# A change to a kernel

A Trainium2 kernel in Tile for eight cores. Each change is traced through the code before it is run; then its result is given, and at the end why.

## The reference

~~~python
import numpy as np
import jax
import jax.numpy as jnp
def _softmax(x, axis=-1):
    return jax.nn.softmax(x, axis=axis)
def _gelu(x):
    return jax.nn.gelu(x, approximate=True)
def _silu(x):
    return jax.nn.silu(x)
def _sigmoid(x):
    return jax.nn.sigmoid(x)
def _layernorm(x, axis=-1, eps=1e-05):
    m = jnp.mean(x, axis=axis, keepdims=True)
    v = jnp.var(x, axis=axis, keepdims=True)
    return (x - m) / jnp.sqrt(v + eps)
def _scatter_add(tgt, idx, src, axis=0):
    return tgt.at[idx].add(src)
def _segment_sum(src, seg, n):
    return jax.ops.segment_sum(src, seg, n)
kernel_name = 'mk_xattn_seq_d1_seqx_r8_24beea'
def setup_float32(seed: int=0):
    np.random.seed(seed)
    _w = jnp.asarray
    def _rec_inputs():
        import jax
        import jax.numpy as jnp
        _rk = jax.random.key(0)
        x = -0.000719 + 1.001 * jax.random.normal(jax.random.fold_in(_rk, 1), (4, 256, 160), jnp.float32)
        _lenS = 256 - jax.random.randint(jax.random.fold_in(_rk, 7), (4,), 0, max(1, 256 // 4) + 1, jnp.int32)
        _lenS2 = 1601 - jax.random.randint(jax.random.fold_in(_rk, 8), (4,), 0, max(1, 1601 // 4) + 1, jnp.int32)
        _ctx_2048P = jax.random.normal(jax.random.fold_in(_rk, 11), (4, 16, 256), jnp.float32)
        _ctx_2048c = jax.random.dirichlet(jax.random.fold_in(_rk, 511), 0.3 * jnp.ones((16,), jnp.float32), (4, 1601))
        _ctx_2048t = jnp.einsum('bsk,bkd->bsd', _ctx_2048c, _ctx_2048P)
        _ctx_2048t = _ctx_2048t * jax.lax.rsqrt(jnp.mean(jnp.square(_ctx_2048t)) + 1e-12) * 0.953939
        ctx_2048 = 0.00257118 + 0.99863 * (_ctx_2048t + 0.3 * jax.random.normal(jax.random.fold_in(_rk, 611), (4, 1601, 256), jnp.float32))
        fside_S_0 = jax.random.uniform(jax.random.fold_in(_rk, 12), (256,), jnp.float32, 0.0, 0.999706)
        return (x, ctx_2048, fside_S_0)
    x, ctx_2048, fside_S_0 = _rec_inputs()
    def _L0_xattn_setup():
        import jax, jax.numpy as jnp
        import numpy as np
        HEADS = 20
        NUM_TOKENS = 4
        IP_SCALE = 1.0
        SEM_SCALE = 0.5
        RESCALE = 1.0
        EPS = 1e-12
        def _l2norm(x, axis=-1):
            n = jnp.sqrt(jnp.sum(x * x, axis=axis, keepdims=True))
            return x / jnp.maximum(n, EPS)
        key = jax.random.key(0)
        ks = jax.random.split(key, 10)
        B, S, C = (2, 128, 160)
        T, E = (81, 256)
        inp = {'hidden_states': jax.random.normal(ks[0], (B, S, C), jnp.float32), 'encoder_hidden_states': jax.random.normal(ks[1], (B, T, E), jnp.float32), 'spatial_mask': jax.random.uniform(ks[2], (S,), jnp.float32), 'W_q': jax.random.normal(ks[3], (C, C), jnp.float32) * C ** (-0.5), 'W_k': jax.random.normal(ks[4], (E, C), jnp.float32) * E ** (-0.5), 'W_v': jax.random.normal(ks[5], (E, C), jnp.float32) * E ** (-0.5), 'W_k_ip': jax.random.normal(ks[6], (E, C), jnp.float32) * E ** (-0.5), 'W_v_ip': jax.random.normal(ks[7], (E, C), jnp.float32) * E ** (-0.5), 'W_out': jax.random.normal(ks[8], (C, C), jnp.float32) * C ** (-0.5), 'b_out': jnp.zeros((C,), jnp.float32)}
        return inp
    _L0_xattn_all = _L0_xattn_setup()
    _L0_xattn_in = {k: v for k, v in _L0_xattn_all.items() if k in ('W_q', 'W_k', 'W_v', 'W_k_ip', 'W_v_ip', 'W_out', 'b_out')}
    del _L0_xattn_all
    return {'x': x, 'ctx_2048': ctx_2048, 'fside_S_0': fside_S_0, 'L0_xattn_W_q': _L0_xattn_in['W_q'], 'L0_xattn_W_k': _L0_xattn_in['W_k'], 'L0_xattn_W_v': _L0_xattn_in['W_v'], 'L0_xattn_W_k_ip': _L0_xattn_in['W_k_ip'], 'L0_xattn_W_v_ip': _L0_xattn_in['W_v_ip'], 'L0_xattn_W_out': _L0_xattn_in['W_out'], 'L0_xattn_b_out': _L0_xattn_in['b_out']}
def reference_float32(x, ctx_2048, fside_S_0, L0_xattn_W_q, L0_xattn_W_k, L0_xattn_W_v, L0_xattn_W_k_ip, L0_xattn_W_v_ip, L0_xattn_W_out, L0_xattn_b_out):
    import jax
    import jax.numpy as jnp
    def _L0_xattn_ref(hidden_states, encoder_hidden_states, spatial_mask, W_q, W_k, W_v, W_k_ip, W_v_ip, W_out, b_out):
        import jax, jax.numpy as jnp
        import numpy as np
        HEADS = 20
        NUM_TOKENS = 4
        IP_SCALE = 1.0
        SEM_SCALE = 0.5
        RESCALE = 1.0
        EPS = 1e-12
        def _l2norm(x, axis=-1):
            n = jnp.sqrt(jnp.sum(x * x, axis=axis, keepdims=True))
            return x / jnp.maximum(n, EPS)
        B, S, C = hidden_states.shape
        H = HEADS
        Dh = C // H
        attn_scale = Dh ** (-0.5)
        residual = hidden_states
        text_ehs = encoder_hidden_states[:, :-NUM_TOKENS]
        ip_ehs = encoder_hidden_states[:, -NUM_TOKENS:]
        def heads(x):
            return x.reshape(B, -1, H, Dh).transpose(0, 2, 1, 3)
        q = heads(hidden_states @ W_q)
        k_t = heads(text_ehs @ W_k)
        v_t = heads(text_ehs @ W_v)
        scores_t = jnp.einsum('bhsd,bhtd->bhst', q, k_t) * attn_scale
        probs_t = jax.nn.softmax(scores_t, axis=-1)
        text_out = jnp.einsum('bhst,bhtd->bhsd', probs_t, v_t)
        text_out = text_out.transpose(0, 2, 1, 3).reshape(B, S, C)
        k_ip = heads(ip_ehs @ W_k_ip)
        v_ip = heads(ip_ehs @ W_v_ip)
        attn_scores = jnp.einsum('bhsd,bhnd->bhsn', q, k_ip) * attn_scale
        qsem = jnp.einsum('bhst,bte->bhse', probs_t, text_ehs)
        qsem = _l2norm(qsem)
        ip_n = _l2norm(ip_ehs)
        sem = jnp.einsum('bhse,bne->bhsn', qsem, ip_n)
        sem = jax.lax.stop_gradient(sem)
        fused = attn_scores + SEM_SCALE * sem
        probs_ip = jax.nn.softmax(fused, axis=-1)
        probs_ip = probs_ip * spatial_mask[None, None, :, None]
        ip_out = jnp.einsum('bhsn,bhnd->bhsd', probs_ip, v_ip)
        ip_out = ip_out.transpose(0, 2, 1, 3).reshape(B, S, C)
        out = text_out + IP_SCALE * ip_out
        out = out @ W_out + b_out
        out = out + residual
        return out / RESCALE
    x = _L0_xattn_ref(x, ctx_2048, fside_S_0, L0_xattn_W_q, L0_xattn_W_k, L0_xattn_W_v, L0_xattn_W_k_ip, L0_xattn_W_v_ip, L0_xattn_W_out, L0_xattn_b_out)
    return x
_drawn_inputs = setup_float32
def setup_float32(seed=0):
    import zlib
    import numpy as np
    out = dict(_drawn_inputs(seed))
    spreads = {'L0_xattn_b_out': (0.0, 0.1)}
    factors = {}
    for name, (base, spread) in spreads.items():
        noise = np.random.default_rng([zlib.crc32(name.encode()), seed]).standard_normal(out[name].shape)
        drawn = base * np.exp(spread * noise) if base else spread * noise
        out[name] = jnp.asarray(drawn.astype(out[name].dtype))
    for name, factor in factors.items():
        out[name] = (out[name] * factor).astype(out[name].dtype)
    return out
def setup_inputs():
    return {k: jnp.asarray(v).astype(jnp.bfloat16) for k, v in setup_float32(0).items()}
def reference(**inputs):
    out = reference_float32(**{k: v.astype(jnp.float32) for k, v in inputs.items()})
    return jax.tree.map(lambda v: v.astype(jnp.bfloat16), out)
~~~

## The kernel

This version passes the check below.

~~~python
import numpy as np
import concourse.bass as bass
import concourse.tile as tile
from concourse import mybir
from concourse.libnrt import PhysicalAddress, get_dma_mask_from_physical, logical_to_physical_core_id
BF = mybir.dt.bfloat16
F32 = mybir.dt.float32
AF = mybir.ActivationFunctionType
OP = mybir.AluOpType
AX = mybir.AxisListType
NG, NJ = 5, 3
NQ = 3
W = 280
UW = 269
SCALE = 8.0 ** -0.5
LN_SCALE = float(2.0 ** 20)
LIMIT = 60.0
def input_shard_spec():
    b = ("core_a", "core_b")
    return {"x": (b, None, None), "ctx_2048": (b, None, None),
            "L0_xattn_W_q": (None, "hbm"), "L0_xattn_W_k": (None, "hbm"), "L0_xattn_W_v": (None, "hbm"),
            "L0_xattn_W_k_ip": (None, "hbm"), "L0_xattn_W_v_ip": (None, "hbm"), "L0_xattn_W_out": ("hbm", None)}
def kernel(tc, ins, outs):
    nc = tc.nc
    out = outs[0]
    x, ctx, fs = ins["x"], ins["ctx_2048"], ins["fside_S_0"]
    wq, wk, wv = ins["L0_xattn_W_q"], ins["L0_xattn_W_k"], ins["L0_xattn_W_v"]
    wki, wvi = ins["L0_xattn_W_k_ip"], ins["L0_xattn_W_v_ip"]
    wo, bo = ins["L0_xattn_W_out"], ins["L0_xattn_b_out"]
    from contextlib import ExitStack
    with ExitStack() as es:
        sb = es.enter_context(tc.tile_pool(name="sb", bufs=1))
        wk_pool = es.enter_context(tc.tile_pool(name="wkp", bufs=2))
        ps = es.enter_context(tc.tile_pool(name="ps", bufs=1, space=bass.MemoryType.PSUM))
        vcopy, acopy, pcopy = nc.vector.tensor_copy, nc.scalar.copy, nc.gpsimd.tensor_copy
        def bank(shape, dt=F32, name="bk", tag="ub"):
            return ps.tile(shape, dt, name=name, tag=tag, bufs=2)
        EC = [sb.tile([128, 12, W], BF, name=f"EC{c}") for c in range(2)]
        main = ctx[0, 0:1536, :].rearrange("(p c) e -> p c e", c=12)
        eye = sb.tile([128, 128], BF, name="eye")
        m16 = sb.tile([128, 4, 4], F32, name="m16")
        maskt = sb.tile([128, 4], F32, name="maskt")
        MK = sb.tile([128, 4, 128], BF, name="MK")
        xt = sb.tile([128, 2, 160], BF, name="xt")
        WQ = sb.tile([80, 176], BF, name="WQ")
        WK = sb.tile([128, 176], BF, name="WK")
        WVI = sb.tile([128, 2, 84], BF, name="WVI")
        WKI = sb.tile([128, 176], BF, name="WKI")
        WVP = sb.tile([128, 2, 80], BF, name="WVP")
        WOT = sb.tile([80, 160], BF, name="WOT")
        WW = sb.tile([120, 160], BF, name="WW")
        m80 = sb.tile([80, 10], F32, name="m80")
        eyeh = sb.tile([128, 128], BF, name="eyeh")
        fsb = sb.tile([128, 2], BF, name="fsb")
        bob = sb.tile([1, 160], BF, name="bob")
        tl = sb.tile([65, 256], BF, name="tl")
        ET5 = sb.tile([128, 5, W], BF, name="ET5")
        warm = sb.tile([128, 512], BF, name="warm")
        ones = sb.tile([128, 128], BF, name="ones")
        one1 = sb.tile([1, 64], BF, name="one1")
        ET_ = mybir.EngineType
        order = es.enter_context(ExitStack())
        order.enter_context(tc.manual_schedule(engines={ET_.PE, ET_.Activation, ET_.DVE, ET_.Pool}))
        nc.scalar.preload_act_table_set("natural_log_exp_and_others")
        nc.vector.memset(warm[:], 0.0)
        nc.vector.memset(eye[:], 1.0)
        nc.vector.memset(m16[:], 1.0)
        nc.gpsimd.affine_select(eye[:], eye[:], [[-1, 128]], OP.is_equal, 0.0, base=0, channel_multiplier=1)
        nc.gpsimd.affine_select(m16[:], m16[:], [[-8, 4], [-32, 4]], OP.is_ge, 0.0, base=0, channel_multiplier=1)
        nc.gpsimd.affine_select(m16[:], m16[:], [[8, 4], [32, 4]], OP.is_ge, 0.0, base=7, channel_multiplier=-1)
        nc.vector.tensor_reduce(maskt[:], m16[:], AX.X, OP.add)
        vcopy(MK[:], maskt[:].unsqueeze(2).to_broadcast([128, 4, 128]))
        nc.sync.dma_start(out=EC[0][:, 0:4, 8:264], in_=main[:, 0:4, :])
        def rows(ap, k):
            return ap.rearrange("(i b k) c -> k i b c", b=2, k=2)[k]
        x0 = x[0, :, :]
        nc.scalar.dma_start(out=xt[0:64], in_=rows(x0, 0))
        nc.gpsimd.dma_start(out=tl[:], in_=ctx[0, 1536:1601, :])
        nc.sync.dma_start(out=xt[64:128], in_=rows(x0, 1))
        nc.scalar.dma_start(out=WK[:, 0:160], in_=wk[:, :].rearrange("(p a) c -> p (a c)", a=2))
        nc.sync.dma_start(out=WQ[:, 0:160], in_=wq[:, :].rearrange("(p a) c -> p (a c)", a=2))
        nc.sync.dma_start(out=EC[0][:, 4:8, 8:264], in_=main[:, 4:8, :])
        nc.scalar.dma_start(out=WVI[:, :, 0:80], in_=wv[:, :].rearrange("(p a) c -> p a c", a=2))
        nc.sync.dma_start(out=EC[0][:, 8:12, 8:264], in_=main[:, 8:12, :])
        for j in range(2):
            nc.sync.dma_start(out=ET5[64 * j:64 * j + 64, :, 8:264],
                              in_=ctx[0, 1536:1600, :].unsqueeze(1).to_broadcast([64, 5, 256]))
        nc.sync.dma_start(out=EC[1][:, :, 8:264], in_=main[:, :, :])
        for k in range(2):
            nc.sync.dma_start(out=fsb[64 * k:64 * k + 64], in_=fs[:].rearrange("(i b k) -> k i b", b=2, k=2)[k])
        nc.sync.dma_start(out=bob[:], in_=bo[:].rearrange("(a c) -> a c", a=1))
        nc.sync.dma_start(out=WKI[:, 0:160], in_=wki[:, :].rearrange("(p a) c -> p (a c)", a=2))
        nc.sync.dma_start(out=WVP[:], in_=wvi[:, :].rearrange("(p a) c -> p a c", a=2))
        nc.sync.dma_start(out=WOT[:], in_=wo[:, :])
        nc.sync.dma_start(out=WW[40:120, :], in_=wo[:, :])
        nc.vector.memset(WQ[:, 160:176], 0.0)
        nc.vector.memset(WK[:, 160:176], 0.0)
        nc.gpsimd.memset(WKI[:, 160:176], 0.0)
        for c in range(2):
            nc.gpsimd.memset(EC[c][:, :, 264:265], 1.0)
        nc.gpsimd.memset(ET5[:, :, 264:265], 1.0)
        nc.gpsimd.memset(ones[:], 4.0)
        nc.gpsimd.memset(one1[:], 0.5)
        nc.gpsimd.memset(m80[:], 1.0)
        nc.gpsimd.affine_select(m80[:], m80[:], [[-8, 10]], OP.is_ge, 0.0, base=0, channel_multiplier=1)
        nc.gpsimd.affine_select(m80[:], m80[:], [[8, 10]], OP.is_ge, 0.0, base=7, channel_multiplier=-1)
        nc.gpsimd.tensor_scalar(eyeh[:], eye[:], 0.5, None, OP.mult)
        lnb = sb.tile([128, 2], F32, name="lnb")
        nc.gpsimd.memset(lnb[:, 0:1], 1e-30)
        nc.gpsimd.memset(lnb[:, 1:2], float(0.5 * np.log(LN_SCALE)))
        def rsqrt(ap):
            nc.scalar.activation(ap, ap, AF.Ln, scale=LN_SCALE, bias=lnb[:, 0:1])
            nc.scalar.activation(ap, ap, AF.Exp, scale=-0.5, bias=lnb[:, 1:2])
        wps = bank([128, 512], F32, "wps", "ua")
        def warmup(k, n):
            for _ in range(k):
                nc.tensor.matmul(wps[:, 0:n], warm[:, 0:128], warm[:, 0:n], start=True, stop=True)
        xT = sb.tile([80, 2, 256], BF, name="xT")
        QR = sb.tile([128, NQ, 256], BF, name="QR")
        QB = [sb.tile([128, 4, 128], BF, name=f"QB_{g}") for g in range(NG)]
        ETs = [sb.tile([128, 2, 4, 128], BF, name=f"ET_{s}") for s in range(NJ)]
        KG = sb.tile([128, NQ, NJ, 128], BF, name="KG")
        VT = sb.tile([128, 12, 84], BF, name="VT")
        def qquads(lo, hi, q_ps):
            for q in range(lo, hi):
                for a in range(2):
                    for r in range(4):
                        nc.tensor.matmul(q_ps[32 * r:32 * r + 32, q - lo, :], WQ[:, 80 * a + 32 * q:80 * a + 32 * q + 32],
                                         xT[:, a, :], start=(a == 0), stop=(a == 1), tile_position=(0, 32 * r),
                                         skip_group_check=True)
            return lambda: vcopy(QR[:, lo:hi, :], q_ps)
        def qmask(g):
            q, m = g // 2, 2 * (g % 2)
            nc.vector.tensor_tensor(QB[g][:].rearrange("p (b j) s -> p b j s", b=2),
                                    QR[:, q, :].rearrange("p (b s) -> p b s", b=2).unsqueeze(2).to_broadcast([128, 2, 2, 128]),
                                    MK[:, m:m + 2].unsqueeze(1).to_broadcast([128, 2, 2, 128]), OP.mult)
        def transposes(s, tps, engs, halves=(0, 1)):
            for eh in halves:
                for c in range(4):
                    nc.tensor.transpose(tps[eh][:, c, :], EC[0][:, 4 * s + c, 8:264].rearrange("p (e a) -> p a e", a=2)[:, eh, :], eye[:])
            for eh in halves:
                if engs[eh]:
                    engs[eh](ETs[s][:, eh], tps[eh])
        def kproj(s, q0, q1, copy, tag):
            kp = bank([128, q1 - q0, 128], F32, "kp", tag)
            for q in range(q0, q1):
                for eh in range(2):
                    for r in range(4):
                        nc.tensor.matmul(kp[32 * r:32 * r + 32, q - q0, :], WK[:, 80 * eh + 32 * q:80 * eh + 32 * q + 32],
                                         ETs[s][:, eh, r, :], start=(eh == 0), stop=(eh == 1),
                                         tile_position=(0, 32 * r), skip_group_check=True)
            return lambda: copy(KG[:, q0:q1, s, :], kp[:])
        def slots(e, c0, c1):
            ap = EC[e][:, c0:c1, :]
            return bass.AP(tensor=ap.tensor, offset=ap.offset, ap=[ap.ap[0], [W, c1 - c0], [UW, 2], [1, 8]])
        def vproj(c0, tag):
            vp = bank([128, 2, 84], F32, "vp", tag)
            for i in range(2):
                c = c0 + i
                for eh in range(2):
                    nc.tensor.matmul(vp[:, i, :], ETs[c // 4][:, eh, c % 4, :], WVI[:, eh, :],
                                     start=(eh == 0), stop=(eh == 1))
            def evac():
                vcopy(VT[:, c0:c0 + 2, :], vp[:])
                fill_v(0, c0, c0 + 2)
                fill_ip(0, c0, c0 + 2)
            return evac
        def fill_v(g, c0=0, c1=12):
            pcopy(slots(g % 2, c0, c1), VT[:, c0:c1, 16 * g:16 * g + 16].rearrange("p c (k d) -> p c k d", k=2))
        def fill_ip(c, c0=0, c1=12):
            pcopy(EC[c][:, c0:c1, 265:269], VT[:, c0:c1, 80:84])
        PT, PTT, UB = {}, {}, {}
        def scores(g, s):
            sc = ps.tile([128, 4, 512], F32, name="sc", tag="sc", bufs=1)
            for r in range(4):
                nc.tensor.matmul(sc[:, r, :], KG[32 * r:32 * r + 32, g // 2, s, :],
                                 QB[g][32 * r:32 * r + 32].rearrange("p h s -> p (h s)"),
                                 start=True, stop=True, tile_position=(32 * r, 0))
            pt = wk_pool.tile([128, 4, 4, 128], BF, name="pt", tag="pt", bufs=7)
            nc.scalar.activation(pt[:].rearrange("p r h s -> p r (h s)"), sc[:], AF.Exp, scale=SCALE)
            PT[g, s] = pt
        def ubank(g, j):
            if (g, j) in UB:
                return UB[g, j], False
            UB[g, j] = bank([128, 512], F32, f"ub{j}", "ua" if j < 2 else "ub")
            return UB[g, j], True
        def umain(g, s, heads, stop=False):
            for j in heads:
                ub, first = ubank(g, j)
                e = EC[g % 2]
                o = 0 if j % 2 == 0 else 8
                for c in range(4):
                    nc.tensor.matmul(ub[:, 0:UW], PT[g, s][:, c, j, :], e[:, 4 * s + c, o:o + UW],
                                     start=(first and c == 0), stop=(stop and c == 3))
        def utail(g, heads, stops=()):
            first = {u: ubank(g, u)[1] for u in heads}
            for u in heads:
                j, bk = u % 2, u // 2
                nc.tensor.matmul(UB[g, u][:, 0:UW], PTT["t"][64 * j:64 * j + 61, g, 128 * bk:128 * bk + 128],
                                 ET5[64 * j:64 * j + 61, g, 8 * j:8 * j + UW],
                                 start=first[u], stop=u in stops, tile_position=(64 * j, 0))
        warmup(5, 512)
        tp0 = [bank([128, 4, 128], BF, "tp0")[:] for _ in range(2)]
        transposes(0, tp0, (vcopy, None), (0,))
        xT_ps = bank([80, 2, 2, 128], BF, "xT_ps", "ua")
        for a in range(2):
            for bk in range(2):
                nc.tensor.transpose(xT_ps[:, a, bk, :], xt[:, bk, :].rearrange("p (c a) -> p a c", a=2)[:, a, :], eye[:])
        acopy(xT[:].rearrange("p a (b s) -> p a b s", b=2), xT_ps[:])
        transposes(0, tp0, (None, vcopy), (1,))
        qquads(0, 1, bank([128, 1, 256], F32, "q0", "ua")[:])()
        kproj(0, 0, 1, acopy, "ub")()
        qmask(0)
        tt = bank([128, 2, 66], BF, "tt", "ua")
        for eh in range(2):
            nc.tensor.transpose(tt[:, eh, 0:65], tl[:].rearrange("p (e a) -> p a e", a=2)[:, eh, :], eye[0:65, 0:65])
        ETT = sb.tile([128, 2, 65], BF, name="ETT")
        vcopy(ETT[:], tt[:, :, 0:65])
        vcopy(WVI[:, :, 80:84], ETT[:, :, 61:65])
        tp1 = bank([128, 2, 4, 128], BF, "tp1")
        transposes(1, [tp1[:, 0], tp1[:, 1]], (vcopy, vcopy))
        scores(0, 0)
        ev = vproj(0, "ua"), vproj(2, "ua")
        ev[0]()
        kproj(1, 0, 1, vcopy, "ub")()
        ev[1]()
        tp2 = bank([128, 2, 4, 128], BF, "tp2")
        transposes(2, [tp2[:, 0], tp2[:, 1]], (vcopy, vcopy))
        qq = qquads(1, 3, bank([128, 2, 256], F32, "q_ps")[:])
        qq()
        scores(0, 1)
        umain(0, 0, (0, 1))
        kproj(2, 0, 1, vcopy, "ub")()
        qmask(1)
        ev = vproj(4, "ub"), vproj(6, "ub")
        ev[0](), ev[1]()
        scores(0, 2)
        KTS = sb.tile([128, NQ, 64], BF, name="KTS")
        KTB = sb.tile([128, NQ, 4, 64], BF, name="KTB")
        VTT = sb.tile([128, 80], BF, name="VTT")
        kt_ps = bank([128, NQ, 64], F32, "kt_ps")
        for q in range(NQ):
            for eh in range(2):
                for r in range(4):
                    nc.tensor.matmul(kt_ps[32 * r:32 * r + 32, q, :], WK[:, 80 * eh + 32 * q:80 * eh + 32 * q + 32],
                                     ETT[:, eh, 0:64], start=(eh == 0), stop=(eh == 1),
                                     tile_position=(0, 32 * r), skip_group_check=True)
        vcopy(KTS[:], kt_ps[:])
        nc.vector.tensor_tensor(KTB[:], KTS[:].unsqueeze(2).to_broadcast([128, NQ, 4, 64]),
                                MK[:, :, 0:64].unsqueeze(1).to_broadcast([128, NQ, 4, 64]), OP.mult)
        umain(0, 1, (0, 1))
        ev = vproj(8, "ub"), vproj(10, "ub")
        ev[0](), ev[1]()
        fill_ip(1)
        fill_v(1)
        scores(1, 0)
        vt_ps = bank([128, 84], F32, "vt_ps")
        for eh in range(2):
            for k in range(2):
                nc.tensor.matmul(vt_ps[64 * k:64 * k + 64, :], ETT[:, eh, 0:64], WVI[:, eh, :],
                                 start=(eh == 0), stop=(eh == 1), tile_position=(0, 64 * k), skip_group_check=True)
        vcopy(VTT[:], vt_ps[:, 0:80])
        vcopy(ET5[:, :, 265:269], vt_ps[:, 80:84].unsqueeze(1).to_broadcast([128, 5, 4]))
        for j in range(2):
            pcopy(ET5[:, :, 269 * j:269 * j + 8], VTT[:].rearrange("p (g q) -> p g q", g=5)[:, :, 8 * j:8 * j + 8])
        kproj(0, 1, 3, vcopy, "ub")()
        umain(0, 2, (0, 1))
        kproj(1, 1, 3, vcopy, "ub")()
        def tails():
            sc = ps.tile([128, 4, 512], F32, name="sc", tag="sc", bufs=1)
            for g in range(NG):
                r, m = g % 4, 2 * (g % 2)
                nc.tensor.matmul(sc[:, r, 256 * (g // 4):256 * (g // 4) + 256],
                                 KTB[32 * r:32 * r + 32, g // 2, m:m + 2].rearrange("p j t -> p (j t)"),
                                 QR[32 * r:32 * r + 32, g // 2, :],
                                 start=True, stop=True, tile_position=(32 * r, 0))
            ptt = sb.tile([128, NG, 256], BF, name="ptt")
            nc.scalar.activation(ptt[:, 0:4], sc[:, :, 0:256], AF.Exp, scale=SCALE)
            nc.scalar.activation(ptt[:, 4], sc[:, 0, 256:512], AF.Exp, scale=SCALE)
            PTT["t"] = ptt
        KB = sb.tile([32, NQ, 4, 4], BF, name="KB")
        VB = sb.tile([80, 10, 4], BF, name="VB")
        SIP = sb.tile([128, 2, 12, 4], F32, name="SIP")
        Y = sb.tile([128, 2, 120], BF, name="Y")
        ipn = sb.tile([128, 4], F32, name="ipn")
        sq = sb.tile([128, 2, 4], BF, name="sq")
        nc.gpsimd.tensor_tensor(sq[:], ETT[:, :, 61:65], ETT[:, :, 61:65], OP.mult)
        fsf = sb.tile([128, 2], F32, name="fsf")
        ipb = []
        def ip_setup1():
            b = bank([128, 512], F32, "ips")
            ipb.append(b)
            ki = b[0:32, 0:12].rearrange("p (u n) -> p u n", n=4)
            for q in range(NQ):
                for eh in range(2):
                    nc.tensor.matmul(ki[:, q, :], WKI[:, 80 * eh + 32 * q:80 * eh + 32 * q + 32], ETT[:, eh, 61:65],
                                     start=(eh == 0), stop=(eh == 1), skip_group_check=True)
            for eh in range(2):
                nc.tensor.matmul(b[0:80, 16:20], WVP[:, eh, :], ETT[:, eh, 61:65],
                                 start=(eh == 0), stop=(eh == 1), skip_group_check=True)
            for eh in range(2):
                nc.tensor.matmul(b[:, 48:52], ones[:], sq[:, eh, :], start=(eh == 0), stop=(eh == 1),
                                 skip_group_check=True)
            nc.vector.tensor_tensor(KB[:], ki.unsqueeze(2).to_broadcast([32, NQ, 4, 4]),
                                    maskt[0:32].unsqueeze(1).unsqueeze(3).to_broadcast([32, NQ, 4, 4]), OP.mult)
            nc.vector.tensor_tensor(VB[:], b[0:80, 16:20].unsqueeze(1).to_broadcast([80, 10, 4]),
                                    m80[:].unsqueeze(2).to_broadcast([80, 10, 4]), OP.mult)
            nc.vector.tensor_scalar(ipn[:], b[:, 48:52], 4e-24, None, OP.max)
            vcopy(fsf[:], fsb[:])
        def ip_setup2():
            (b,) = ipb
            sip = b[:, 64:160]
            for bk in range(2):
                for q in range(NQ):
                    nc.tensor.matmul(sip[:, 48 * bk + 16 * q:48 * bk + 16 * q + 16], QR[0:32, q, 128 * bk:128 * bk + 128],
                                     KB[:, q].rearrange("p j n -> p (j n)"), start=True, stop=True, skip_group_check=True)
            nc.vector.tensor_scalar(SIP[:].rearrange("p b h n -> p (b h n)"), sip, SCALE, None, OP.mult)
        def vo_setup():
            b = bank([128, 512], F32, "vo")
            nc.tensor.matmul(b[0:40, 0:160], VB[:].rearrange("p h n -> p (h n)"), WOT[:], start=True, stop=True)
            vcopy(WW[0:40, :], b[0:40, 0:160])
        kmx = sb.tile([128, NQ], F32, name="kmx")
        ktm = sb.tile([128, NQ], F32, name="ktm")
        qmx = sb.tile([128, NQ], F32, name="qmx")
        zz = sb.tile([128, NQ, 16], BF, name="zz")
        flag = sb.tile([1, 1], mybir.dt.int32, name="flag")
        def kbound(q):
            nc.vector.tensor_reduce(kmx[:, q:q + 1], KG[:, q].rearrange("p s t -> p (s t)"), AX.X, OP.max,
                                    apply_absolute_value=True)
        def qbound():
            nc.vector.tensor_reduce(ktm[:], KTS[:], AX.X, OP.max, apply_absolute_value=True)
            nc.vector.tensor_reduce(qmx[:], QR[:], AX.X, OP.max, apply_absolute_value=True)
        def bound():
            nc.vector.tensor_tensor(kmx[:], kmx[:], ktm[:], OP.max)
            nc.vector.tensor_tensor(kmx[:], kmx[:], qmx[:], OP.mult)
            nc.vector.tensor_tensor(zz[:], kmx[:].unsqueeze(2).to_broadcast([128, NQ, 16]),
                                    m16[:].rearrange("p j r -> p (j r)").unsqueeze(1).to_broadcast([128, NQ, 16]), OP.mult)
        def bound2():
            bd = bank([1, 40], F32, "bd", "ub")
            nc.tensor.matmul(bd[:], ones[:, 0:1], zz[:].rearrange("p q n -> p (q n)")[:, 0:40], start=True, stop=True)
            bm = sb.tile([1, 1], F32, name="bm")
            nc.vector.tensor_reduce(bm[:], bd[:], AX.X, OP.max)
            nc.vector.tensor_scalar(flag[:], bm[:], 4.0 * LIMIT / SCALE, None, OP.is_gt)
        US = {}
        def ucopy(g, pr):
            if pr == 0:
                US[g] = wk_pool.tile([128, 2, 1064], F32, name="us", tag="us", bufs=2)
            for j in (2 * pr, 2 * pr + 1):
                b = (j % 2) * UW
                vcopy(US[g][:, pr, b:b + UW], UB[g, j][:, 0:UW])
        def phase(*gens):
            gens = list(gens)
            while gens:
                for z in list(gens):
                    if next(z, 1):
                        gens.remove(z)
        def finalize(g, by_act=()):
            us = US[g]
            mid = us[:, :, 264:264 + 522].rearrange("p a (b k) -> p a b k", k=261)
            zv = mid[:, :, :, 0]
            ipv = mid[:, :, :, 1:5]
            vv = us[:, :, 0:1060].rearrange("p a (b k) -> p a b k", k=530)[:, :, :, 0:8]
            rz = wk_pool.tile([128, 2, 2], F32, name="rz", tag="rz")
            nsq = wk_pool.tile([128, 2, 2], F32, name="nsq", tag="nsq")
            f = wk_pool.tile([128, 2, 2], F32, name="f", tag="f")
            fu = wk_pool.tile([128, 4, 4], F32, name="fu", tag="fu")
            mx = wk_pool.tile([128, 4], F32, name="mx", tag="mx")
            zi = wk_pool.tile([128, 4], F32, name="zi", tag="zi")
            f4 = fu[:].rearrange("p (a b) n -> p a b n", a=2)
            z4 = zi[:].rearrange("p (a b) -> p a b", a=2)
            nc.vector.reciprocal(rz[:], zv)
            yield 0
            for u in range(4):
                junk = wk_pool.tile([128, 256], BF, name="junk", tag="junk", bufs=4)
                e0 = 8 if u % 2 == 0 else UW
                a, b = u // 2, u % 2
                ev = us[:, a, e0:e0 + 256]
                if a in by_act:
                    nc.scalar.activation(junk[:], ev, AF.Square, scale=rz[:, a, b:b + 1], accum_out=f[:, a, b:b + 1])
                else:
                    nc.vector.scalar_tensor_tensor(junk[:], ev, rz[:, a, b:b + 1], ev, OP.mult, OP.mult,
                                                   accum_out=nsq[:, a, b:b + 1])
                    yield 0
            nc.vector.tensor_tensor(Y[:, :, 40 + 16 * g:56 + 16 * g].rearrange("p a (b d) -> p a b d", b=2), vv,
                                    rz[:].unsqueeze(3).to_broadcast([128, 2, 2, 8]), OP.mult)
            yield 0
            k = 2 - len(by_act)
            nc.vector.tensor_tensor(f[:, 0:k], nsq[:, 0:k], rz[:, 0:k], OP.mult)
            yield 0
            nc.vector.tensor_tensor(f4, ipv, ipn[:].unsqueeze(1).unsqueeze(1).to_broadcast([128, 2, 2, 4]), OP.mult)
            yield 1
            rsqrt(f[:])
            nc.vector.scalar_tensor_tensor(f[:], f[:], 1e12, rz[:], OP.min, OP.mult)
            yield 0
            nc.vector.tensor_tensor(f4, f4, f[:].unsqueeze(3).to_broadcast([128, 2, 2, 4]), OP.mult)
            yield 0
            nc.vector.tensor_tensor(f4, f4, SIP[:, :, 2 * g:2 * g + 2], OP.add)
            yield 0
            nc.vector.tensor_reduce(mx[:], fu[:], AX.X, OP.max)
            yield 0
            nc.vector.tensor_tensor(fu[:], fu[:], mx[:].unsqueeze(2).to_broadcast([128, 4, 4]), OP.subtract)
            yield 1
            nc.scalar.activation(fu[:], fu[:], AF.Exp)
            nc.vector.tensor_reduce(zi[:], fu[:], AX.X, OP.add)
            yield 0
            nc.vector.reciprocal(zi[:], zi[:])
            yield 0
            nc.vector.tensor_tensor(z4, z4, fsf[:].unsqueeze(2).to_broadcast([128, 2, 2]), OP.mult)
            yield 0
            nc.vector.tensor_tensor(Y[:, :, 8 * g:8 * g + 8].rearrange("p a (b n) -> p a b n", b=2), f4,
                                    z4.unsqueeze(3).to_broadcast([128, 2, 2, 4]), OP.mult)
            yield 1
        def small():
            return [wk_pool.tile([128, n], F32, name=nm, tag=nm, bufs=5) for nm, n in (("st", 8), ("wl", 4), ("ful", 4))]
        def finalize_last(g, u, tiles, ub=None, vs=None):
            st, w, fu = tiles
            bk, h = u // 2, 2 * g + u % 2
            nsq, rz, f, nm, zi = (st[:, i:i + 1] for i in range(5))
            if ub is None:
                ub = UB[g, u]
                e0, zc, vc = (8, 264, 0) if u % 2 == 0 else (0, 256, 261)
                vs = ub[:, vc:vc + 8]
            else:
                e0, zc = 0, 256
            junk = wk_pool.tile([128, 256], BF, name="junkl", tag="junkl", bufs=2)
            nc.vector.reciprocal(rz, ub[:, zc:zc + 1])
            nc.scalar.activation(junk[:], ub[:, e0:e0 + 256], AF.Square, scale=rz, accum_out=nsq)
            yield 0
            nc.vector.scalar_tensor_tensor(w[:], ub[:, zc + 1:zc + 5], rz, ipn[:], OP.mult, OP.mult)
            yield 0
            nc.vector.tensor_scalar(Y[:, bk, 40 + 8 * h:48 + 8 * h], vs, rz, None, OP.mult)
            rsqrt(nsq)
            yield 1
            nc.vector.tensor_scalar(f, nsq, 1e12, None, OP.min)
            yield 0
            nc.vector.scalar_tensor_tensor(fu[:], w[:], f, SIP[:, bk, h, :], OP.mult, OP.add)
            yield 0
            nc.vector.tensor_reduce(nm, fu[:], AX.X, OP.max, negate=True)
            nc.scalar.activation(fu[:], fu[:], AF.Exp, bias=nm, accum_out=zi)
            yield 1
            nc.vector.reciprocal(zi, zi)
            yield 0
            nc.vector.tensor_scalar(Y[:, bk, 4 * h:4 * h + 4], fu[:], zi, fsf[:, bk:bk + 1], OP.mult, OP.mult)
            yield 1
        A, B = (0, 1), (2, 3)
        every = [sb.tile([128, 2, 2, 320], BF, name=f"every{b}") for b in range(2)]
        total = [sb.tile([128, 2, 320], BF, name=f"total{b}") for b in range(2)]
        mine = [sb.tile([64, 2, 160], BF, name=f"mine{b}") for b in range(2)]
        tails()
        kproj(2, 1, 3, vcopy, "ub")()
        umain(0, 0, B)
        scores(1, 1)
        utail(0, A, A)
        umain(0, 1, B)
        umain(0, 2, B)
        ucopy(0, 0)
        qmask(2)
        scores(1, 2)
        utail(0, B, B)
        ucopy(0, 1)
        fill_v(2)
        for g in range(1, NG - 1):
            umain(g, 0, A)
            if g == 1:
                ip_setup1()
            if g == 2:
                vo_setup()
            if g == 3:
                bound2()
            scores(g + 1, 0)
            if g == 1:
                rsqrt(ipn[:])
            umain(g, 1, A)
            if g == 1:
                ip_setup2()
            fz = finalize(g - 1)
            phase(fz)
            if g + 2 < NG:
                qmask(g + 2)
            if g == 1:
                kbound(0)
                kbound(1)
            if g == 2:
                for e in every:
                    nc.gpsimd.memset(e[:], 0.0)
                kbound(2)
                qbound()
                bound()
            umain(g, 0, B)
            scores(g + 1, 1)
            utail(g, A + B)
            umain(g, 1, B)
            umain(g, 2, A, True)
            ucopy(g, 0)
            phase(fz)
            scores(g + 1, 2)
            umain(g, 2, B, True)
            ucopy(g, 1)
            if g + 2 < NG:
                fill_v(g + 2)
                phase(fz)
            else:
                old = fz
        g = NG - 1
        tiles = [small() for _ in range(4)]
        last = [finalize_last(g, u, tiles[u]) for u in range(4)]
        umain(g, 0, A)
        umain(g, 1, A)
        utail(g, A + B)
        umain(g, 2, A, True)
        for s in range(NJ):
            umain(g, s, (2,), s == 2)
        for s in range(NJ):
            umain(g, s, (3,), s == 2)
        fz = finalize(g - 1, (1,))
        phase(fz, old)
        phase(fz, last[0])
        phase(fz, last[1])
        phase(last[0])
        phase(last[1], last[0])
        phase(last[2], last[1])
        big = nc.values_load(flag[0:1, 0:1], min_val=0, max_val=1)
        with tc.If(big > 0, preferred_fallthrough_block=True):
            P = sb.tile([128, 4, 384], BF, name="P")
            Pt = sb.tile([128, 64], BF, name="Pt")
            PF = sb.tile([128, 13, 128], BF, name="PF")
            nc.vector.memset(Pt[:], 0.0)
            for i in range(20):
                g, u = i // 4, i % 4
                hd, q = 2 * g + u % 2, g // 2
                sc = ps.tile([128, 4, 512], F32, name="scf", tag="sc", bufs=1)
                for r in range(4):
                    qh = QB[g][32 * r:32 * r + 32, u, :]
                    t0 = 0 if r % 2 == 0 else 29
                    nc.tensor.matmul(sc[:, r, 0:384], qh, KG[32 * r:32 * r + 32, q].rearrange("p s t -> p (s t)"),
                                     start=True, stop=True, tile_position=(32 * r, 0))
                    nc.tensor.matmul(sc[:, r, 384:416], qh, KTS[32 * r:32 * r + 32, q, t0:t0 + 32],
                                     start=True, stop=True, tile_position=(32 * r, 0), skip_group_check=True)
                nm = wk_pool.tile([128, 1], F32, name="nmf", tag="nmf")
                nc.vector.tensor_reduce(nm[:], sc[:, :, 0:416], AX.XY, OP.max, negate=True)
                nc.vector.tensor_scalar(nm[:], nm[:], SCALE, None, OP.mult)
                nc.scalar.activation(P[:], sc[:, :, 0:384], AF.Exp, scale=SCALE, bias=nm[:])
                nc.scalar.activation(Pt[:, 0:32], sc[:, 0, 384:416], AF.Exp, scale=SCALE, bias=nm[:])
                nc.scalar.activation(Pt[:, 32:61], sc[:, 1, 387:416], AF.Exp, scale=SCALE, bias=nm[:])
                pp = ps.tile([128, 4, 1024], BF, name="pp", tag="sc", bufs=1)
                for c in range(12):
                    nc.tensor.transpose(pp[:, c // 4, 128 * (c % 4):128 * (c % 4) + 128],
                                        P[:, c % 4, 128 * (c // 4):128 * (c // 4) + 128], eye[:])
                nc.tensor.transpose(pp[0:64, 3, 0:128], Pt[:], eye[:])
                acopy(PF[:, 0:12, :].rearrange("p (b c) s -> p b (c s)", b=3), pp[:, 0:3, 0:512])
                acopy(PF[0:64, 12, :], pp[0:64, 3, 0:128])
                again = (g, u) == (NG - 1, 3)
                ue = UB[g, u] if again else bank([128, 512], F32, "ue", "ua")
                uv = None if again else bank([128, 512], F32, "uv", "ua")
                for c in range(13):
                    n = 128 if c < 12 else 61
                    lhs = PF[0:n, c, :]
                    if again:
                        re = EC[0][:, c, 8:8 + UW] if c < 12 else ET5[0:n, g, 8:8 + UW]
                        nc.tensor.matmul(ue[:, 0:UW], lhs, re, start=(c == 0), stop=(c == 12))
                        continue
                    re = EC[0][:, c, 8:269] if c < 12 else ET5[0:n, g, 8:269]
                    rv = VT[:, c, 8 * hd:8 * hd + 8] if c < 12 else VTT[0:n, 8 * hd:8 * hd + 8]
                    nc.tensor.matmul(ue[:, 0:261], lhs, re, start=(c == 0), stop=(c == 12))
                    nc.tensor.matmul(uv[:, 0:8], lhs, rv, start=(c == 0), stop=(c == 12))
                if again:
                    continue
                z = finalize_last(g, u, tiles[u] if g == NG - 1 else small(), ue, uv[:, 0:8])
                phase(z)
                if (g, u) != (NG - 1, 2):
                    phase(z)
                    phase(z)
        g = NG - 1
        fin = ps.tile([128, 4, 512], F32, name="fin", tag="sc", bufs=1)
        yT = sb.tile([120, 2, 128], BF, name="yT")
        yT_ps = [fin[0:120, 3 * bk, 0:64].bitcast(BF) for bk in range(2)]
        o_ps = [[fin[0:64, 1 + k, 0:160] for k in range(2)], [bank([64, 160], F32, f"o{k}", "ua")[:] for k in range(2)]]
        def base(bk):
            for k in range(2):
                nc.tensor.matmul(o_ps[bk][k], eyeh[:, 64 * k:64 * k + 64], xt[:, bk, :], start=True, stop=False)
                nc.tensor.matmul(o_ps[bk][k], one1[:], bob[:], start=False, stop=False)
        def project(bk):
            for k in range(2):
                nc.tensor.matmul(o_ps[bk][k], yT[:, bk, 64 * k:64 * k + 64], WW[:], start=False, stop=True)
        phase(last[3])
        phase(last[2])
        phase(last[3])
        phase(last[2])
        nc.tensor.transpose(yT_ps[0], Y[:, 0, :], eye[:])
        acopy(yT[:, 0, :], yT_ps[0])
        base(0)
        base(1)
        project(0)
        phase(last[3])
        nc.tensor.transpose(yT_ps[1], Y[:, 1, :], eye[:])
        vcopy(yT[:, 1, :], yT_ps[1])
        for k in range(2):
            acopy(mine[0][:, k, :], o_ps[0][k])
        project(1)
        for k in range(2):
            (vcopy, acopy)[k](mine[1][:, k, :], o_ps[1][k])
        with tc.collective(replica_groups=[list(range(8))], shared_outs=[e[:] for e in every], sems=2) as cc:
            for bk in range(2):
                for arm in tc.SwitchCoreId([ET_.Pool]):
                    def core(r):
                        return logical_to_physical_core_id(arm.logical - arm.logical % 8 + r, arm.node_id_4, trn_type="TRN2")
                    rank, root = arm.logical % 8, core(0)
                    pa = PhysicalAddress.from_phys(root, node_id=arm.node_id_4)
                    p0 = 64 * (rank // 2 % 2)
                    cc.remote_dma(every[bk][p0:p0 + 64, rank // 4, rank % 2, :], mine[bk][:].rearrange("p k o -> p (k o)"),
                                  remote_sem=cc.sems[bk], pid=pa.pnc, routing_id=pa.rid,
                                  dma_engine_mask=get_dma_mask_from_physical(arm.pa.phys, root))
                    if rank == 0:
                        cc.wait_inc(cc.sems[bk], sum(bin(get_dma_mask_from_physical(core(r), root)).count("1")
                                                     for r in range(8)), acquire=[every[bk][:]])
        for bk in range(2):
            for hb in range(2):
                nc.vector.tensor_tensor(total[bk][:, hb, :], every[bk][:, hb, 0, :], every[bk][:, hb, 1, :], OP.add)
                (nc.sync, nc.scalar)[hb].dma_start(
                    out=out[2 * hb:2 * hb + 2, :, :].rearrange("b (i t k) o -> t (b i) (k o)", t=2, k=2)[bk],
                    in_=total[bk][:, hb, :])
        order.close()
~~~

## The check

Each version is built for the chip and then run in the instruction-level simulator with its race detector on. The run must end, and the outputs must be finite and agree with the reference within bounds. A version can fail by a data race, a semaphore race, a deadlock, NaN or inf, wrong values, a read of memory that it has not written, or a refusal by the build. The simulator fills memory that was never written with NaN and refuses most reads of bytes that still belong to an earlier tile. Tile gives a tile its slot at its first write; tiles of one tag take their slots in the order in which the code first writes them, while other ready work may be reordered; a deadlock over slots is found when the kernel is built.

## Change 1, to the kernel above

~~~diff
--- before.py
+++ after.py
@@ -14,6 +14,8 @@
 UW = 269
 SCALE = 8.0 ** -0.5
 LN_SCALE = float(2.0 ** 20)
+PRE = "f 0 f f 1 f f 00 000 f 11 f f 2 f 00 22"
+POST = "111 3 11 22 2 33 3 33 33"
 LIMIT = 60.0
 def input_shard_spec():
     b = ("core_a", "core_b")
@@ -48,16 +50,14 @@
         WKI = sb.tile([128, 176], BF, name="WKI")
         WVP = sb.tile([128, 2, 80], BF, name="WVP")
         WOT = sb.tile([80, 160], BF, name="WOT")
-        WW = sb.tile([120, 160], BF, name="WW")
+        WW = sb.tile([121, 160], BF, name="WW")
         m80 = sb.tile([80, 10], F32, name="m80")
         eyeh = sb.tile([128, 128], BF, name="eyeh")
         fsb = sb.tile([128, 2], BF, name="fsb")
-        bob = sb.tile([1, 160], BF, name="bob")
         tl = sb.tile([65, 256], BF, name="tl")
         ET5 = sb.tile([128, 5, W], BF, name="ET5")
         warm = sb.tile([128, 512], BF, name="warm")
         ones = sb.tile([128, 128], BF, name="ones")
-        one1 = sb.tile([1, 64], BF, name="one1")
         ET_ = mybir.EngineType
         order = es.enter_context(ExitStack())
         order.enter_context(tc.manual_schedule(engines={ET_.PE, ET_.Activation, ET_.DVE, ET_.Pool}))
@@ -88,7 +88,7 @@
         nc.sync.dma_start(out=EC[1][:, :, 8:264], in_=main[:, :, :])
         for k in range(2):
             nc.sync.dma_start(out=fsb[64 * k:64 * k + 64], in_=fs[:].rearrange("(i b k) -> k i b", b=2, k=2)[k])
-        nc.sync.dma_start(out=bob[:], in_=bo[:].rearrange("(a c) -> a c", a=1))
+        nc.sync.dma_start(out=WW[120:121, :], in_=bo[:].rearrange("(a c) -> a c", a=1))
         nc.sync.dma_start(out=WKI[:, 0:160], in_=wki[:, :].rearrange("(p a) c -> p (a c)", a=2))
         nc.sync.dma_start(out=WVP[:], in_=wvi[:, :].rearrange("(p a) c -> p a c", a=2))
         nc.sync.dma_start(out=WOT[:], in_=wo[:, :])
@@ -100,7 +100,6 @@
             nc.gpsimd.memset(EC[c][:, :, 264:265], 1.0)
         nc.gpsimd.memset(ET5[:, :, 264:265], 1.0)
         nc.gpsimd.memset(ones[:], 4.0)
-        nc.gpsimd.memset(one1[:], 0.5)
         nc.gpsimd.memset(m80[:], 1.0)
         nc.gpsimd.affine_select(m80[:], m80[:], [[-8, 10]], OP.is_ge, 0.0, base=0, channel_multiplier=1)
         nc.gpsimd.affine_select(m80[:], m80[:], [[8, 10]], OP.is_ge, 0.0, base=7, channel_multiplier=-1)
@@ -281,9 +280,10 @@
         KB = sb.tile([32, NQ, 4, 4], BF, name="KB")
         VB = sb.tile([80, 10, 4], BF, name="VB")
         SIP = sb.tile([128, 2, 12, 4], F32, name="SIP")
-        Y = sb.tile([128, 2, 120], BF, name="Y")
+        Y = sb.tile([128, 2, 121], BF, name="Y")
         ipn = sb.tile([128, 4], F32, name="ipn")
         sq = sb.tile([128, 2, 4], BF, name="sq")
+        nc.gpsimd.memset(Y[:, :, 120:121], 0.5)
         nc.gpsimd.tensor_tensor(sq[:], ETT[:, :, 61:65], ETT[:, :, 61:65], OP.mult)
         fsf = sb.tile([128, 2], F32, name="fsf")
         ipb = []
@@ -354,7 +354,7 @@
                 for z in list(gens):
                     if next(z, 1):
                         gens.remove(z)
-        def finalize(g, by_act=()):
+        def finalize(g, by_act=(), early=False):
             us = US[g]
             mid = us[:, :, 264:264 + 522].rearrange("p a (b k) -> p a b k", k=261)
             zv = mid[:, :, :, 0]
@@ -399,8 +399,11 @@
             nc.vector.tensor_reduce(mx[:], fu[:], AX.X, OP.max)
             yield 0
             nc.vector.tensor_tensor(fu[:], fu[:], mx[:].unsqueeze(2).to_broadcast([128, 4, 4]), OP.subtract)
+            if early:
+                nc.scalar.activation(fu[:], fu[:], AF.Exp)
             yield 1
-            nc.scalar.activation(fu[:], fu[:], AF.Exp)
+            if not early:
+                nc.scalar.activation(fu[:], fu[:], AF.Exp)
             nc.vector.tensor_reduce(zi[:], fu[:], AX.X, OP.add)
             yield 0
             nc.vector.reciprocal(zi[:], zi[:])
@@ -425,11 +428,11 @@
             junk = wk_pool.tile([128, 256], BF, name="junkl", tag="junkl", bufs=2)
             nc.vector.reciprocal(rz, ub[:, zc:zc + 1])
             nc.scalar.activation(junk[:], ub[:, e0:e0 + 256], AF.Square, scale=rz, accum_out=nsq)
+            rsqrt(nsq)
             yield 0
             nc.vector.scalar_tensor_tensor(w[:], ub[:, zc + 1:zc + 5], rz, ipn[:], OP.mult, OP.mult)
             yield 0
             nc.vector.tensor_scalar(Y[:, bk, 40 + 8 * h:48 + 8 * h], vs, rz, None, OP.mult)
-            rsqrt(nsq)
             yield 1
             nc.vector.tensor_scalar(f, nsq, 1e12, None, OP.min)
             yield 0
@@ -512,13 +515,13 @@
             umain(g, s, (2,), s == 2)
         for s in range(NJ):
             umain(g, s, (3,), s == 2)
-        fz = finalize(g - 1, (1,))
+        fz = finalize(g - 1, (1,), True)
+        gens = dict(zip("f0123", [fz] + last))
+        def steps(seq):
+            for ch in seq.replace(" ", ""):
+                next(gens[ch])
         phase(fz, old)
-        phase(fz, last[0])
-        phase(fz, last[1])
-        phase(last[0])
-        phase(last[1], last[0])
-        phase(last[2], last[1])
+        steps(PRE)
         big = nc.values_load(flag[0:1, 0:1], min_val=0, max_val=1)
         with tc.If(big > 0, preferred_fallthrough_block=True):
             P = sb.tile([128, 4, 384], BF, name="P")
@@ -567,31 +570,26 @@
                     continue
                 z = finalize_last(g, u, tiles[u] if g == NG - 1 else small(), ue, uv[:, 0:8])
                 phase(z)
-                if (g, u) != (NG - 1, 2):
+                if g < NG - 1 or u == 0:
                     phase(z)
                     phase(z)
-        g = NG - 1
+        yT = sb.tile([121, 2, 128], BF, name="yT")
         fin = ps.tile([128, 4, 512], F32, name="fin", tag="sc", bufs=1)
-        yT = sb.tile([120, 2, 128], BF, name="yT")
-        yT_ps = [fin[0:120, 3 * bk, 0:64].bitcast(BF) for bk in range(2)]
-        o_ps = [[fin[0:64, 1 + k, 0:160] for k in range(2)], [bank([64, 160], F32, f"o{k}", "ua")[:] for k in range(2)]]
+        yT_ps = [fin[0:121, 3, 0:64].bitcast(BF), bank([121, 128], BF, "yt", "ua")[:]]
+        o_ps = [[fin[0:64, 1 + k, 0:160] for k in range(2)], [bank([64, 160], F32, "o10", "ua")[:], fin[0:64, 0, 0:160]]]
         def base(bk):
             for k in range(2):
                 nc.tensor.matmul(o_ps[bk][k], eyeh[:, 64 * k:64 * k + 64], xt[:, bk, :], start=True, stop=False)
-                nc.tensor.matmul(o_ps[bk][k], one1[:], bob[:], start=False, stop=False)
         def project(bk):
             for k in range(2):
                 nc.tensor.matmul(o_ps[bk][k], yT[:, bk, 64 * k:64 * k + 64], WW[:], start=False, stop=True)
-        phase(last[3])
-        phase(last[2])
-        phase(last[3])
-        phase(last[2])
-        nc.tensor.transpose(yT_ps[0], Y[:, 0, :], eye[:])
-        acopy(yT[:, 0, :], yT_ps[0])
         base(0)
         base(1)
+        steps(POST[:-5])
+        nc.tensor.transpose(yT_ps[0], Y[:, 0, :], eye[:])
+        vcopy(yT[:, 0, :], yT_ps[0])
         project(0)
-        phase(last[3])
+        steps(POST[-5:])
         nc.tensor.transpose(yT_ps[1], Y[:, 1, :], eye[:])
         vcopy(yT[:, 1, :], yT_ps[1])
         for k in range(2):
~~~

### Trace

1. The diff, hunk by hunk.
 - Constants: adds the strings `PRE` and `POST`.
 - Tiles: `WW` grows from 120 to 121 rows; `bob` and `one1` go.
 - DMA: the bias goes to `WW[120:121, :]`.
 - Pool: the `one1` memset goes.
 - `Y` becomes `[128, 2, 121]`, with a Pool memset of column 120 to 0.5.
 - `finalize`: gains `early`, which issues Exp one step sooner.
 - `finalize_last`: `rsqrt(nsq)` moves to its first step.
 - Schedule: the `phase` calls before the If become `steps(PRE)`.
 - If body: the extra phases run for `g < NG - 1 or u == 0`.
 - Tail: `yT` has 121 rows; `yT_ps[1]` is a `ua` bank; `o_ps[1]` is one `ua` bank plus `fin` bank 0. The bias matmul goes. `base` precedes the steps, `POST` is split at -5, and the first `yT` copy moves to VectorE.

2. Does the bias keep its factor? Before, `one1` (0.5) times `bob` gave 0.5·b on each core. Now `Y[:, :, 120:121]` is 0.5, so row 120 of `yT` is 0.5 and multiplies `WW[120] = b`. `vcopy(WW[0:40, :], ...)`, the DMA into `WW[40:120]` and the DMA into `WW[120:121]` write disjoint rows, covering 0 to 120. `project` contracts over 121 rows, below 128. The value closes.

3. Is the odd row of `Y` legal? Row 1 of `Y` starts at element 121, byte 242. The Trainium skill (SBUF, operand start alignment) asks only for a multiple of the element size, here 2 bytes. The transposes write 128 columns, an even count at unit step from a bank start, or from the start of bank 3 of `fin`. By the PSUM page each 2-byte pair then fills an aligned word. This closes.

4. PSUM banks at the tail. `fin` bank 0 holds `o_ps[1][1]`, banks 1 and 2 hold `o_ps[0]`, and bank 3 holds `yT_ps[0]`; `o10` and `yt` take the two `ua` slots. Does an open group share a bank with another `start=True`? `base` opens four groups in four different banks, and the transposes use two others. No bits are cleared under an open group.

5. Can the `ua` slots be had? Before the If they last belonged to `UB[4,0]` and `UB[4,1]`. All reads of a `UB` bank by `finalize_last` are in its first three steps. `PRE` gives u=0 eight steps and u=1 three (`1`, `11`), so both banks are released before `base(1)` writes `o10`. In the If, `ue` and `uv` are read only in `phase(z)`, which runs through step 3. `again` reuses `UB[4,3]`, tag `ub`, whose first reads come in `POST`. No slot cycle appears. `o10` is written before `yt` although its `tile()` call is later; slots follow first writes, so this closes.

6. The moved `rsqrt(nsq)`: Square's `accum_out=nsq` precedes Ln and Exp on ScalarE, with Tile tracking the bytes. Step 4, `min(nsq, 1e12)`, comes later. The `early` Exp follows the subtract and precedes the `zi` reduce. Both close.

7. Step counts for `fz = finalize(3, (1,), True)`. Yields in order: reciprocal; u=0; u=1; `Y`; `f`; then `ipv` with `yield 1`. That is 6, all consumed by `phase(fz, old)`. Remaining: rsqrt and stt, times `f`, add SIP, max, subtract and Exp, reduce, reciprocal, `z4`, `Y`: 9. The `f` characters in `PRE` are 1+2+2+1+2+1 = 9. It completes and does not overrun.

8. Step counts for `finalize_last`. Its yields are (1) reciprocal, Square and rsqrt; (2) `w`; (3) text `Y`; (4) `f`; (5) `fu`; (6) `nm` and Exp; (7) `reciprocal(zi, zi)`; (8) `Y[:, bk, 4 * h:4 * h + 4]`. A full run needs 8 `next` calls.
 - u=0: `0`, `00`, `000`, `00` = 8 in `PRE`. Complete.
 - u=1: 3 in `PRE`; `111` and `11` = 5 in `POST`. Total 8.
 - u=3: `3`, `33`, `3`, `33`, `33` = 8 in `POST`. Complete.
 - u=2: `2`, `22` = 3 in `PRE`; `22`, `2` = 3 in `POST`. Total 6.

9. Is the shortfall of u=2 made up elsewhere? `POST` has 24 characters, so `POST[-5:]` is `"33 33"` and `POST[:-5]` is `"111 3 11 22 2 33 3 "`. The split loses nothing and adds no `2`. No `phase(last[2])` is left after the change; before it, three phases ran u=2 to step 8. The If body gives (4, 2) only `phase(z)`, since `g < NG - 1 or u == 0` is false, so that `z` also stops after step 3. Steps 7 and 8 of u=2 are therefore never emitted.

10. Which bytes does step 8 of u=2 own? g=4, u=2 gives bk=1, h=8, hence `Y[:, 1, 32:36]`. Could another writer cover them? `finalize(g)` writes ip columns 8g to 8g+7 for g = 0 to 3, ending at 31. `finalize_last` with u=3 has h=9, columns 36 to 39. Text columns start at 40, and the new memset covers 120 only. u=0 writes columns 32 to 35 in row 0 of the pair dimension, not row 1. Nothing writes `Y[:, 1, 32:36]`.

11. Who reads them? `nc.tensor.transpose(yT_ps[1], Y[:, 1, :], eye[:])` reads all 121 columns. `Y` is a `bufs=1` tile under its own name, so no earlier tile left finite numbers there: the simulator's fill is NaN. Rows 32 to 35 of `yT[:, 1]` become NaN, `project(1)` contracts over them, and `mine[1]`, `every[1]`, `total[1]` and half of the output become NaN. On every schedule this holds, whatever `flag` says.

12. Remaining place: the collective and its semaphores are untouched, and `mine[0]` still reads `fin` banks 1 and 2 while `project(1)` writes bank 0 and `o10`. The reads and writes use different banks.

13. Weighing. Bias folding, bank layout, slots and the moved activations close. One fault is certain: `PRE` and `POST` advance u=2 six steps of eight, leaving four columns of `Y` unwritten before a full-width transpose. The root is an unwritten read, which sits close to G. In this transpose the fill makes the read show as NaN on the way to the output, so the forecast is NaN.

Verdict before the run: it produces NaN or inf (chance of passing: 3 in 100).

### Result

The version produced NaN or inf.

~~~text
concourse.bass_interp.WorkerFailure: Worker process crashed during simulation: 1 (exit code 1), 2 (exit code 1), 3 (exit code 1), 4 (exit code 1), 5 (exit code 1), 6 (exit code 1), 7 (exit code 1), 8 (exit code 1)
Worker 1 raised bass_rust.NonfiniteError: yt_2545 has 512 nan elements, 3.3057851239669422%
(The other workers' errors are in this exception's `raised`, and on stderr.)
~~~

## Trying a fix

Steps 9 to 11 found this fault. `yt_2545` is `yT_ps[1]`, 121 by 128: its 512 NaNs are four rows of 128, 3.3058%, matching the unwritten `Y[:, 1, 32:36]`. The `POST` string must supply two more `2` steps before the second transpose.

~~~diff
--- before.py
+++ after.py
@@ -16,5 +16,5 @@
 LN_SCALE = float(2.0 ** 20)
 PRE = "f 0 f f 1 f f 00 000 f 11 f f 2 f 00 22"
-POST = "111 3 11 22 2 33 3 33 33"
+POST = "111 3 11 22 2 33 3 22 33 33"
 LIMIT = 60.0
 def input_shard_spec():
~~~

u=2 now takes three steps in `PRE` and five in `POST`, eight in all, so `Y[:, 1, 32:36]` is written before `yT_ps[1]`. The last five characters stay `33 33`, so the split is unchanged and no generator overruns. The added steps read `zi` after its Exp and touch no PSUM. They serve the If path too. The remaining risk is a fault in the collective or the values that the NaN hid; the message's exact count makes another missing piece of `Y` unlikely. Chance of passing: 93 in 100.

The patched version passed the check.

The pass confirms that two more `2` steps before the second transpose fill the missing columns; the patched version was not run on a chip. The patch cures the fault and keeps every part of the change. Both added VectorE steps stand ahead of `vcopy(yT[:, 0, :], yT_ps[0])`. Placing them after `project(0)` instead was not run.

## Why change 1 failed

The rule comes from the code: a generator stepped with bare `next` emits only the segments it is asked for, and nothing completes it at the end. Before the change `phase` protected these lines. Each call ran a generator on to its next `yield 1`, so the schedule had to count stages, not single yields.

On a chip (not run) this would do harm: the printed code never computes these four image-token weights of head 8, so `project(1)` would multiply whatever bytes lay there into half of the output rows.

The trace in hindsight. The forecast was right. Steps 8 to 11 decided it, and they hold. Recounts agree: nine `f` steps, eight for u=0, u=1 and u=3, and 24 characters with spaces in the failing `POST`. The patched version keeps the folded bias, the `fin` and `ua` bank layout and the earlier `rsqrt(nsq)`, so its pass supports steps 2 to 6 in the simulator. That NaN would go on into `mine[1]`, `total[1]` and the output was not seen in a run, since the check stopped at `yt`.

To carry over. When phase-driven generators are replaced by a hand-written string of single steps, count the characters per generator over all strings, on both paths of the If, against its yields. Then find the writer of every column that the final full-width transpose reads.
